# A change to a kernel

A Trainium2 kernel in raw Bass. Each change is traced through the code before it is run; then its result is given, and at the end why.

## The inputs

From the reference program:

~~~python
kernel_name = 'mk_decoder_preln_d1_seqx_r4_34b5cd'
~~~

The reference program's inputs, by name, type and shape:

~~~text
x: float32 [8, 512, 256]
ctx_768: float32 [8, 512, 192]
L0_attn_Wq: float32 [256, 512]
L0_attn_Wk: float32 [256, 512]
L0_attn_Wv: float32 [256, 512]
L0_attn_Wo: float32 [512, 256]
L0_xattn_Wq: float32 [256, 256]
L0_xattn_bq: float32 [256]
L0_xattn_Wk: float32 [192, 256]
L0_xattn_bk: float32 [256]
L0_xattn_Wv: float32 [192, 256]
L0_xattn_bv: float32 [256]
L0_xattn_Wo: float32 [256, 256]
L0_xattn_bo: float32 [256]
L0_ffn_Wr: float32 [256, 8]
L0_ffn_br: float32 [8]
L0_ffn_W_up: float32 [4, 256, 682]
L0_ffn_b_up: float32 [4, 682]
L0_ffn_W_down: float32 [8, 682, 256]
L0_ffn_b_down: float32 [8, 256]
~~~

## The kernel

This version passes the check below. Parts that the changes do not touch are left out, as marked.

~~~python
from contextlib import ExitStack
import concourse.bass as bass
from concourse import mybir
F32, BF16, F16 = mybir.dt.float32, mybir.dt.bfloat16, mybir.dt.float16
U32, I32 = mybir.dt.uint32, mybir.dt.int32
ALU = mybir.AluOpType
ACT = mybir.ActivationFunctionType
AX = mybir.AxisListType
P = 128
SHIFT_UNIT = 64.0
MASKED = -1.0e30
LN_EPS = 1e-5
RSQRT_BITS = float(0x5F3759DF)
NEWTON_STEPS = 3
NEWTON_OPS = 4 * NEWTON_STEPS
# ... lines 16 to 21 stand in the diff
    dve.tensor_scalar(v, var, LN_EPS, None, ALU.add).then_inc(semaphore, 1)
    dve.wait_ge(semaphore, before + 1)
    dve.tensor_scalar(y.bitcast(U32), v.bitcast(U32), 1, None, ALU.logical_shift_right).then_inc(semaphore, 1)
    dve.tensor_scalar(neg_half, v, -0.5, None, ALU.mult).then_inc(semaphore, 1)
    dve.wait_ge(semaphore, before + 3)
    dve.tensor_scalar(y.bitcast(I32), y.bitcast(I32), -1.0, RSQRT_BITS, ALU.mult, ALU.add).then_inc(semaphore, 1)
def newton(pool, y, neg_half, one_half, t, semaphore, before):
    n = before
    for _ in range(NEWTON_STEPS):
        for out, in0, in1, op in ((t, y, y, ALU.mult), (t, t, neg_half, ALU.mult), (t, t, one_half, ALU.add),
                                  (y, y, t, ALU.mult)):
            pool.tensor_tensor(out, in0, in1, op).then_inc(semaphore, 1)
            n = n + 1
            pool.wait_ge(semaphore, n)
# ... lines 36 to 44 stand in the diff
        for b in range(batches):
# ... lines 46 to 55 stand in the diff
    def prologue(self):
# ... lines 57 to 75 stand in the diff
            out += [("tr", i) for i in range(4 if self.cross else 2)]
        return out
    def at(self, section, *key):
        if isinstance(section, (str, int)):
            return self.table[(section,) + key]
        bank, one = self.table[(1,) + key]
        again, two = self.table[(2,) + key]
        assert bank == again
        return bank, section * (two - one) + (2 * one - two)
def attention(nc, stack, name, cross, x, src, weights, consts):
    B, NT, C = x.shape[1], x.shape[2], x.shape[3]
    last_batch = B - 1
    CD = 16 if cross else 32
    CK = src.shape[-1]
    KT = [(0, P), (1, CK - P)]
    NV = 16 * CD
    SCALE = 0.25
    WID = [512] * 4 if cross else [512, 384, 256, 128]
    Q0 = [512 - w for w in WID]
# ... lines 95 to 101 stand in the diff
    PER_UNIT = 16 * RESTACKS
    PROJECTED = projected_after(cross)
    WEIGHTS = 4 * TILES + (16 if cross else 3)
    ident, mask_qk, mask_kq, ident_b = consts["ident"], consts["mask_qk"], consts["mask_kq"], consts["ident_b"]
    def sb(n, shape, dt=F32):
        return stack.enter_context(nc.sbuf_tensor(f"{name}_{n}", shape, dt))
    def ps(n, shape):
        return stack.enter_context(nc.psum_tensor(f"{name}_{n}", shape, F32))
    def sem(n):
        return stack.enter_context(nc.semaphore(f"{name}_{n}"))
    wq = sb("wq", [P, 2, 16 * CD])
    wk = sb("wk", [P, 2, 16 * CD])
    wv = sb("wv", [P, 2, NV])
    wo = sb("wo", [P, 4, C])
# ... lines 116 to 122 left out
    qh, ql, kh, kl = (sb(n, [P, TILES, 512], F16) for n in ("qh", "ql", "kh", "kl"))
    qs = sb("qs", [P, 4, 4, 512], F16)
    ks = sb("ks", [P, 4, 4, 512], F16)
    rowmax = sb("rowmax", [P, 2, 16])
    shift_h = sb("shift_h", [16, 2, P], F16)
# ... lines 128 to 150 stand in the diff
    ln_stats, ln_aggr, ln_rstd, xn_ready = sem("ln_stats"), sem("ln_aggr"), sem("ln_rstd"), sem("xn_ready")
    hi_ready = sem("hi_ready")
    restacked = {w: [sem(f"{w}_restacked{g}") for g in range(4)] for w in "qk"}
# ... lines 154 to 161 stand in the diff
    def turns(b, g):
        return 2 * b + g // 2
    def wait(eng, semaphore, value):
        if not isinstance(value, int) or value > 0:
            eng.wait_ge(semaphore, value)
    def fill(eng, use):
        bank, n = use
        wait(eng, free[bank], n)
        return work[bank]
    def filled(eng, use):
        bank, n = use
        eng.wait_ge(full[bank], n + 1)
        return work[bank]
    def freed(eng, use):
        eng.wait_ge(free[use[0]], use[1] + 1)
    N_TR = 4 if cross else 2
    def last_transposes(b, section):
        if isinstance(b, int) and b == 0:
            return [banks.at("pro", "tr", i) for i in range(N_TR)]
# ... lines 181 to 186 stand in the diff
            to = dst[SPLIT * s:SPLIT * s + SPLIT, g, :, :]
            for r in range(32 // CD):
                row = 32 * g + CD * r
                eng.dma_start(to if CD == 32 else to.rearrange("p (t r) n -> p r t n", t=2)[:, r],
                              part[row:row + CD, :, :]).then_inc(restacked[what][g], 16)
    def steps(eng, emit, prologue, epilogue):
        prologue()
        for g in range(4):
            emit(0, g, True, False)
        with eng.Fori(1, last_batch) as b:
            for g in range(4):
                emit(b, g, False, False)
        for g in range(4):
            emit(last_batch, g, False, True)
        epilogue()
    block = stack.enter_context(nc.Block())
    @block.sync
    def _(sp):
        if not cross:
            sp.dma_start(x[:, 0, :, :], src[0].rearrange("(t p) c -> p t c", p=P)).then_inc(first_loaded, 16)
        for w_sb, w, tiles in ((wq, weights["Wq"], [(0, P), (1, P)]), (wk, weights["Wk"], KT)):
            for t, rows in tiles:
                columns = w[t * P:t * P + rows, :].rearrange("p (g m k) -> p m g k", g=4, k=32)
                for m in range(TILES):
                    sp.dma_start(w_sb[0:rows, t, m * P:(m + 1) * P].rearrange("p (g k) -> p g k", g=4), columns[:, m])\
                      .then_inc(weights_loaded, 16)
# ... lines 213 to 219 stand in the diff
            for b_sb, w in ((bq, weights["bq"]), (bk, weights["bk"])):
                for g in range(4):
                    sp.dma_start(b_sb[32 * g:32 * g + 32, :], w[64 * g:64 * g + 64].rearrange("(t k) -> k t", t=2),
                                 allow_slow_non_contiguous=True).then_inc(weights_loaded, 16)
            sp.dma_start(bv[:, :], weights["bv"].rearrange("(a n) -> a n", a=1).to_broadcast([P, NV])).then_inc(weights_loaded, 16)
            sp.dma_start(bo[:, :], weights["bo"].rearrange("(a n) -> a n", a=1).to_broadcast([P, C])).then_inc(weights_loaded, 16)
        else:
            sp.dma_start(wo[:, :, :], weights["Wo"].rearrange("(g p) n -> p g n", p=P)).then_inc(weights_loaded, 16)
        def load_context(b):
            if not (isinstance(b, int) and b == 0):
                transposed(sp, b - 1)
            sp.dma_start(ctx_in[:, :, 0:CK], src[b].rearrange("(t p) c -> p t c", p=P)).then_inc(src_loaded, 16)
        def place_shift(b, g, section, key):
            freed(sp, banks.at(section, *key, "mt"))
            for r, part in enumerate((shift_h, shift_l)):
                sp.dma_start(qs[SHIFT_ROW + r:SHIFT_ROW + r + 1, g, :, :].rearrange("p j (i c) -> p (j i) c", c=P),
                             part[:, g % 2, :]).then_inc(shift_placed[g % 2], 16)
# ... lines 237 to 268 stand in the diff
            for b in range(1, B):
                wait(pool, src_loaded, 16 * (b - 1))
                pool.dma_start(x[:, b, :, :], src[b].rearrange("(t p) c -> p t c", p=P)).then_inc(src_loaded, 16)
        pool.memset(qs[:, :, :, :], 0.0).then_inc(consts_set, 1)
        pool.memset(ks[:, :, :, :], 0.0).then_inc(consts_set, 1)
        pool.wait_ge(consts_set, 2)
        pool.memset(ks[SHIFT_ROW:SHIFT_ROW + 2, :, :, :], SHIFT_UNIT).then_inc(consts_set, 1)
# ... lines 276 to 281 stand in the diff
            pool.memset(val[:, :, :, CD:], 1.0).then_inc(consts_set, 1)
            pool.wait_ge(weights_loaded, 16 * WEIGHTS)
        def deviations(b):
# ... lines 285 to 291 left out
        def prologue():
            deviations(0)
        def emit(b, g, first, last):
# ... lines 295 to 298 left out
    def _(pe):
        def transposes(b, section, g):
            pe.wait_ge(xn_ready, 4 * b + 4)
            for c in range(2):
                use = banks.at(section, *g, "tr", c)
                dst = fill(pe, use)
                for i in range(NT):
                    ins = pe.transpose(dst[:, i * P:(i + 1) * P], xn[:, i, c * P:(c + 1) * P], ident[:, :])
                ins.then_inc(full[use[0]], 1)
            if cross:
                pe.wait_ge(src_loaded, 16 * b + 16)
                for c, rows in KT:
                    use = banks.at(section, *g, "tr", 2 + c)
                    dst = fill(pe, use)
                    for i in range(NT):
                        ins = pe.transpose(dst[:, i * P:(i + 1) * P], ctx_in[:, i, c * P:(c + 1) * P], ident[:, :])
                    ins.then_inc(full[use[0]], 1)
        def project(b, tile, section, key):
            if tile == 0:
                for use in last_transposes(b, section)[-2:]:
                    freed(pe, use)
            for what, w in (("q", wq), ("k", wk)):
                use = banks.at(section, *key, what, tile)
                dst = fill(pe, use)
                tiles = KT if what == "k" else [(0, P), (1, P)]
                act = kvT if what == "k" else xnT
                for t, rows in tiles:
# ... lines 326 to 337 stand in the diff
                                start=True, stop=cross)
                if not cross:
                    ins = pe.matmul(dst[:, i * P:w], ident_b[:, :], mask_qk[:, :], start=False, stop=True)
# ... lines 341 to 348 stand in the diff
                pe.wait_ge(shift_placed[g % 2], SHIFT_DMA * turns(b, g) + SHIFT_DMA)
            wait(pe, exp_done, 8 * unit(b, g) + 2 * j + half - 1)
            for kb in (2 * half, 2 * half + 1):
                at = OFF[kb] - 1024 * half
                dst = score[half][:, at:at + WID[kb]]
                ins = pe.matmul(dst, ks[0:STACK, g, j, kb * P:(kb + 1) * P], qs[0:STACK, g, j, Q0[kb]:512],
                                start=True, stop=cross)
                if not cross:
                    ins = pe.matmul(score[half][:, at:at + P], ident_b[:, :], mask_kq[:, :], start=False, stop=True)
            ins.then_inc(scores_ready, 1)
        def weigh(b, g, kb, section=None):
# ... lines 360 to 366 stand in the diff
            cols = slice(Q0[kb], 512)
            for j in range(4):
                lhs = val[:, kb, 4 * g + j, :] if cross else val[:, kb, (4 * g + j) * CD:(4 * g + j + 1) * CD]
                ins = pe.matmul(out_ps[32 * j:32 * j + 32, cols], lhs, probs[:, g % 2, j, OFF[kb]:OFF[kb] + WID[kb]],
                                start=kb == 0, stop=kb == 3, tile_position=(0, 32 * j))
            if kb == 3 and cross:
                ins.then_inc(pv_done, 1)
        def add_up(b, g, kb):
            for j in range(4):
                ins = pe.matmul(sum_ps[32 * j:32 * j + 32, Q0[kb]:512], consts["ones"][:, 0:32],
                                probs[:, g % 2, j, OFF[kb]:OFF[kb] + WID[kb]],
# ... lines 378 to 388 stand in the diff
                dst = fill(pe, use)
                tiles = (2 * n, 2 * n + 1) if cross else (n,)
                for m, i in enumerate(tiles):
                    for t, rows in KT:
# ... lines 393 to 400 stand in the diff
                for m in range(2):
                    i = 2 * n + m
                    for g in range(4):
                        ins = pe.matmul(dst[:, m * C:(m + 1) * C], attT[:, g, i * P:(i + 1) * P], wo[:, g, :],
                                        start=g == 0, stop=g == 3)
# ... lines 406 to 426 stand in the diff
                if begun:
                    weigh(*ahead(b, g, -1), j, b)
# ... lines 429 to 442 stand in the diff
                transposes(b + 1, b, (g,))
        def epilogue():
            for kb in range(4):
# ... lines 446 to 454 stand in the diff
        def high_parts(b, tile, section, key):
            if tile == 0 and not (isinstance(b, int) and b == 0):
                for r in restacked.values():
                    act.wait_ge(r[3], PER_UNIT * b)
            for what, dst in (("q", qh), ("k", kh)):
                use = banks.at(section, *key, what, tile)
                ps_ = filled(act, use)
                if cross:
                    bias = (bq if what == "q" else bk)[:, tile:tile + 1]
# ... lines 464 to 486 stand in the diff
            for n in range(V_USES):
                use = banks.at(section, g, "v", n)
                ps_ = filled(act, use)
                act.activation(val[:, n, :], ps_[:, :], ACT.Copy).then_inc(free[use[0]], 1)
        def keep_transposed(b, section, g):
            for c in range(4 if cross else 2):
                use = banks.at(section, *g, "tr", c)
                ps_ = filled(act, use)
                dst, rows = (xnT, P) if c < 2 else (ctxT, KT[c - 2][1])
                act.activation(dst[0:rows, c % 2, :], ps_[0:rows, :], ACT.Copy).then_inc(free[use[0]], 1)
        def prologue():
            if cross:
                act.wait_ge(weights_loaded, 16 * WEIGHTS)
            keep_transposed(0, "pro", ())
            for t in range(TILES):
# ... lines 502 to 522 stand in the diff
        def statistics(b):
            if not cross:
                if isinstance(b, int) and b == 0:
# ... lines 526 to 536 left out
        def layer_norm(b):
            dve.wait_ge(ln_rstd, NEWTON_OPS * b + NEWTON_OPS)
            if not (isinstance(b, int) and b == 0):
                transposed(dve, b - 1)
            for i in range(NT):
                dve.tensor_scalar(xn[:, i, :], x[:, b, i, :], meanvar[:, i, 0:1], rstd[:, i:i + 1],
                                  ALU.subtract, ALU.mult).then_inc(xn_ready, 1)
        def low_parts(b, tile, section, key):
            for m, (what, hi, lo) in enumerate((("q", qh, ql), ("k", kh, kl))):
                use = banks.at(section, *key, what, tile)
                dve.wait_ge(hi_ready, 2 * (TILES * b + tile) + m + 1)
                if cross:
                    bias = (bq if what == "q" else bk)[:, tile:tile + 1]
                    ins = dve.scalar_tensor_tensor(out=lo[:, tile, :], in0=work[use[0]][:, :], scalar=bias,
                                                   in1=hi[:, tile, :], op0=ALU.add, op1=ALU.subtract)
# ... lines 552 to 560 stand in the diff
                ins.then_inc(free[use[0]], 1)
        def shift_low(b, g, section, key):
            use = banks.at(section, *key, "mt")
# ... lines 564 to 580 stand in the diff
                use = banks.at(section, g, "v", n)
                ps_ = filled(dve, use)
                for m in range(2):
                    ins = dve.tensor_tensor(val[:, 2 * n + m, :, 0:CD],
                                            ps_[:, m * NV:(m + 1) * NV].rearrange("p (h d) -> p h d", h=16),
                                            bv[:, :].rearrange("p (h d) -> p h d", h=16), ALU.add)
                ins.then_inc(free[use[0]], 1)
        def residual(b, section, key):
            if cross:
                dve.wait_ge(bo_added, b + 1)
            for n in range(2):
                use = banks.at(section, *key, "wo", n)
                ps_ = filled(dve, use)
                xs = x[:, b, 2 * n:2 * n + 2, :].rearrange("p t c -> p (t c)")
                dve.tensor_tensor(xs, xs, ps_[:, :], ALU.add).then_inc(free[use[0]], 1)
        def prologue():
# ... lines 597 to 599 left out
            layer_norm(0)
            for t in range(TILES):
                low_parts(0, t, "pro", ())
# ... lines 603 to 629 stand in the diff
    B, NT, C = x.shape[1], x.shape[2], x.shape[3]
    T = B * NT
    E = a["L0_ffn_W_down"].shape[0]
# ... lines 633 to 636 left out
    Q = CAP // P
# ... lines 638 to 641 left out
    HI, LO = CAP // 32, 32
    BITS = 30
    outer = stack
    rows = nc.dram_tensor("token_rows", [T * P, ROW], F32).ap()
    def sb(n, shape, dt=F32, s=None):
        return (s or outer).enter_context(nc.sbuf_tensor("ffn_" + n, shape, dt))
    def sem(n):
        return outer.enter_context(nc.semaphore("ffn_" + n))
# ... lines 650 to 653 left out
    ident = sb("ident", [P, P])
    mid = sb("mid", [P, FT, CAP])
    down_cleared, up_loaded, down_loaded = sem("down_cleared"), sem("up_loaded"), sem("down_loaded")
    DOWN_DMAS = 3 * E
    UP_DMAS = 2 + GROUPS
    x_stored, rows_stored, gates_stored = sem("x_stored"), sem("rows_stored"), sem("gates_stored")
    with ExitStack() as s:
# ... lines 661 to 670 left out
        ones_b, before = sb2("ones_b", [P, P], BF16), sb2("before", [P, P], BF16)
# ... lines 672 to 677 left out
        count, need = sb2("count", [P, E]), sb2("need", [P, E])
# ... lines 679 to 692 left out
        consts_made, const_steps, router_loaded = sem("consts_made"), sem("const_steps"), sem("router_loaded")
        ln_stats, ln_aggr, ln_guess, ln_rstd, xn_ready = (sem(n) for n in ("ln_stats", "ln_aggr", "ln_guess", "ln_rstd", "xn_ready"))
        turned, turned_kept, logits_done, logits_kept = (sem(n) for n in ("turned", "turned_kept", "logits_done", "logits_kept"))
        chain, shifted, exps_done, gates_ready = (sem(n) for n in ("chain", "shifted", "exps_done", "gates_ready"))
        over_ready, over_counted, search, mask_ready, mask_counted = (
            sem(n) for n in ("over_ready", "over_counted", "search", "mask_ready", "mask_counted"))
        picks_ready, picked, folded_ready, idx_turned, idx_ready = (
            sem(n) for n in ("picks_ready", "picked", "folded_ready", "idx_turned", "idx_ready"))
        with nc.Block() as block:
            @block.sync
            def _(sp):
# ... lines 704 to 729 left out
                sp.wait_ge(x_stored, 16 * B)
                sp.wait_ge(rows_stored, 16 * B)
                sp.wait_ge(gates_stored, 16)
            @block.gpsimd
            def _(pool):
# ... lines 735 to 742 left out
                step(pool.affine_select(out=ident[:, :], in_=ident[:, :], compare_op=ALU.not_equal, fill=1.0, base=0,
                                        pattern=[[-1, P]], channel_multiplier=1))
                step(pool.memset(ones_b[:, :], 1.0))
                step(pool.memset(before[:, :], 1.0))
                step(pool.affine_select(out=before[:, :], in_=before[:, :], compare_op=ALU.is_gt, fill=0.0, base=0,
                                        pattern=[[1, P]], channel_multiplier=-1))
                step(pool.memset(diag[:, :, :], 1.0))
                step(pool.affine_select(out=diag[:, :, :], in_=diag[:, :, :], compare_op=ALU.is_ge, fill=0.0, base=0,
                                        pattern=[[-HI, E], [0, LO]], channel_multiplier=1))
                step(pool.affine_select(out=diag[:, :, :], in_=diag[:, :, :], compare_op=ALU.is_ge, fill=0.0, base=HI - 1,
                                        pattern=[[HI, E], [0, LO]], channel_multiplier=-1))
# ... lines 754 to 768 left out
            def _(dve):
# ... lines 770 to 783 left out
                with dve.Fori(0, B) as b:
                    for i in range(NT):
                        dve.tensor_scalar(xn[:, b, i, :], x[:, b, i, :], meanvar[:, 4 * b + i, 0:1],
                                          rstd[:, bass.ds(4 * b + i, 1)], ALU.subtract, ALU.mult).then_inc(xn_ready, 1)
# ... lines 788 to 792 left out
                dve.wait_ge(logits_kept, B)
                step(dve.tensor_reduce(red[:, :], logits[:, :, :], AX.X, ALU.max))
                dve.tensor_tensor(logits[:, :, :], logits[:, :, :], red[:, :].unsqueeze(2).broadcast_to([P, T, E]),
                                  ALU.subtract).then_inc(shifted, 1)
# ... lines 797 to 799 left out
                dve.tensor_tensor(gates[:, :, :], logits[:, :, :], red[:, :].unsqueeze(2).broadcast_to([P, T, E]),
                                  ALU.mult).then_inc(gates_ready, 1)
# ... lines 802 to 806 left out
                with dve.Fori(0, BITS) as k:
# ... lines 808 to 817 left out
                    dve.scalar_tensor_tensor(out=trial[:, :], in0=count[:, :], scalar=float(CAP), in1=trial[:, :],
                                             op0=ALU.is_ge, op1=ALU.mult).then_inc(search, 1)
# ... lines 820 to 839 left out
                dve.tensor_scalar(over[:, :, :], sel[:, :, :], 1.0, None, ALU.mult).then_inc(mask_ready, 1)
# ... lines 841 to 849 left out
                dve.wait_ge(rows_stored, 16 * B)
# ... lines 851 to 868 left out
            def _(act):
                with act.Fori(0, B) as b:
                    for c in range(2):
                        act.wait_ge(turned, 2 * b + c + 1)
                        act.activation(xT[:, c, :], turn_ps[c][:, :], ACT.Copy).then_inc(turned_kept, 1)
                act.wait_ge(shifted, 1)
                act.activation(logits[:, :, :], logits[:, :, :], ACT.Exp).then_inc(exps_done, 1)
            @block.tensor
            def _(pe):
# ... lines 878 to 917 left out
                pe.transpose(idxT_ps[0:LO, 0:P], folded[:, :], ident[:, :]).then_inc(idx_turned, 1)
    taken = [sb(f"taken{i}", [P, Q, ROW]) for i in range(2)]
    takenT = sb("takenT", [P, 2, CAP])
    made = [sb(f"made{i}", [P, Q, C]) for i in range(2)]
# ... lines 922 to 924 left out
    gathered = [sem(f"gathered{i}") for i in range(2)]
    added, turned2, turned2_kept, up_done, silu_done, down_done, made_ready = (
        sem("e_" + n) for n in ("added", "turned", "turned_kept", "up_done", "silu_done", "down_done", "made_ready"))
    out_rows = out.rearrange("b n c -> (b n) c")
    with nc.Block() as block:
        @block.gpsimd
        def _(pool):
# ... lines 932 to 940 left out
            for e in range(E):
# ... lines 942 to 945 left out
                for q in range(Q):
                    pool.wait_ge(made_ready, Q * e + q + 1)
                    pool.indirect_dma_start(
                        out=out_rows, out_offset=bass.IndirectOffsetOnAxis(ap=idx[:, e * Q + q:e * Q + q + 1], axis=0),
                        in_=made[e % 2][:, q, :], in_offset=None, compute_op=ALU.add).then_inc(added, 16)
            pool.wait_ge(added, 16 * Q * E)
        @block.tensor
        def _(pe):
            def turn(e):
# ... lines 955 to 1000 left out
        def _(dve):
# ... lines 1002 to 1007 left out
            for e in range(E):
# ... lines 1009 to 1012 left out
                for q in range(Q):
                    n = Q * e + q
                    dve.wait_ge(down_done, n + 1)
                    dve.tensor_scalar(made[e % 2][:, q, :], down_ps[n % 2][:, 0:C], taken[e % 2][:, q, C + e:C + e + 1],
                                      None, ALU.mult).then_inc(made_ready, 1)
# ... lines 1018 to 1024 stand in the diff
    with nc.Block() as block:
        @block.gpsimd
        def _(pool):
            for n, v in (("ident", 0.0), ("spread", 0.0), ("ident_b", 0.0), ("mask_qk", 0.0), ("mask_kq", 0.0),
                         ("ones", 1.0)):
                pool.memset(c[n][:, :], v).then_inc(cleared, 1)
            pool.wait_ge(cleared, 6)
            for n in ("ident", "ident_b"):
# ... lines 1033 to 1045 stand in the diff
    with ExitStack() as whole:
        x = whole.enter_context(nc.sbuf_tensor("x_sb", [P, B, N // P, C], F32))
        with ExitStack() as s:
            consts = make_consts(nc, s)
            with ExitStack() as phase:
                attention(nc, phase, "self", False, x, a["x"], {n: a["L0_attn_" + n] for n in ("Wq", "Wk", "Wv", "Wo")}, consts)
            if until >= 2:
                with ExitStack() as phase:
                    attention(nc, phase, "cross", True, x, a["ctx_768"],
                          {n: a["L0_xattn_" + n] for n in ("Wq", "Wk", "Wv", "Wo", "bq", "bk", "bv", "bo")}, consts)
        if until < 3:
            st = whole.enter_context(nc.semaphore("st"))
            with nc.Block() as block:
                @block.sync
                def _(sp):
                    for b in range(B):
                        sp.dma_start(out[b].rearrange("(t p) c -> p t c", p=P), x[:, b, :, :]).then_inc(st, 16)
                    sp.wait_ge(st, 16 * B)
# ... lines 1064 to 1085 left out
~~~

## The check

Each version is built for the chip and then run in the instruction-level simulator with its race detector on. The run must end, and the outputs must be finite and agree with the reference within bounds. A version can fail by a data race, a semaphore race, a deadlock, NaN or inf, wrong values, a read of memory that it has not written, or a refusal by the build. The simulator fills memory that was never written with NaN and refuses most reads of bytes that still belong to an earlier tile.

## Change 1, to the kernel above

~~~diff
--- before.py
+++ after.py
@@ -16,6 +16,7 @@
 SHIFT_ROW = 96
 STACK = 98
 SHIFT_DMA = 2 * 16
+RINV_SCALE = 1024.0
 def ahead(b, g, d):
     return b + (g + d) // 4, (g + d) % 4
 def guess(dve, y, v, neg_half, var, semaphore, before):
@@ -36,9 +37,9 @@
 def projected_after(cross):
     return [1, 3] if cross else [0, 1, 2, 3]
 class WorkBanks:
-    def __init__(self, cross, batches):
+    def __init__(self, cross, batches, banks):
         self.cross, self.batches = cross, batches
-        self.table, self.count = {}, [0, 0]
+        self.table, self.count = {}, [0] * banks
         self.turn = 0
         for key in self.prologue():
             self._add(("pro",) + key)
@@ -46,10 +47,10 @@
             for g in range(4):
                 for key in self.step(b, g):
                     self._add((b, g) + key)
-        for key in (("wo", 0), ("wo", 1)):
+        for key in (("sp", 0), ("sp", 1), ("wo", 0), ("wo", 1)):
             self._add(("epi",) + key)
     def _add(self, key):
-        bank = self.turn % 2
+        bank = self.turn % len(self.count)
         self.turn += 1
         self.table[key] = (bank, self.count[bank])
         self.count[bank] += 1
@@ -57,19 +58,27 @@
         out = [("tr", i) for i in range(4 if self.cross else 2)]
         for n in range(2 if self.cross else 4):
             out += [("q", n), ("k", n)]
-        return out + [("mx", j, i) for j in range(4) for i in range(4)] + [("mt",)]
+        return out + [("mx", j, i) for j in range(4) for i in range(4)] + [("mt",)] + [("mx", 4, i) for i in range(4)]
     def step(self, b, g):
         last = b == self.batches - 1
         out = []
         for j in range(4):
-            if not (last and g == 3):
-                out += [("mx", j, i) for i in range(4)]
-            if j == 0 and g == 1 and b >= 1:
+            head = (j + 1) % 4
+            if j < 3 and not (last and g == 3):
+                out += [("mx", head, i) for i in range(4)]
+            if j == 3:
+                if not (last and g >= 2):
+                    out += [("mx", 0, 0)]
+                if not (last and g == 3):
+                    out += [("mt",)]
+                if not (last and g >= 2):
+                    out += [("mx", 0, i) for i in range(1, 4)]
+            if j == 0 and g == 2 and b >= 1:
                 out += [("wo", 0), ("wo", 1)]
             if g == 1 and not last and j in projected_after(self.cross):
                 out += [("q", projected_after(self.cross).index(j)), ("k", projected_after(self.cross).index(j))]
-        if not (last and g == 3):
-            out += [("mt",)]
+        if b >= 1 or g >= 2:
+            out += [("sp",)]
         if g == 0:
             out += [("v", i) for i in range(2 if self.cross else 4)]
         if g == 0 and not last:
@@ -95,7 +104,8 @@
     OFF = [0, 512, 1024, 1536] if cross else [0, 512, 1024, 1280]
     EXP = [1024, 1024] if cross else [896, 384]
     SPLIT = CD
-    banks = WorkBanks(cross, B)
+    WORK = 3 if cross else 2
+    banks = WorkBanks(cross, B, WORK)
     V_USES = 2 if cross else 4
     TILES = 16 * CD // P
     RESTACKS = 3 * (2 if cross else 1)
@@ -128,23 +138,27 @@
     shift_l = sb("shift_l", [16, 2, P], F16)
     probs = sb("probs", [P, 2, 4, 2048])
     attT = sb("attT", [P, 4, 512])
-    rinv = sb("rinv", [P, 512])
+    raw = sb("raw", [P, 512])
+    sums_c, rinv_c = sb("sums_c", [P, 16]), sb("rinv_c", [P, 16])
+    rinv_cs = sb("rinv_cs", [P, 2, 16], F16)
+    rinv_rows = sb("rinv_rows", [P, 512], F16)
     if cross:
         ctx_in = sb("ctx_in", [P, NT, 2 * P])
         ctxT = sb("ctxT", [P, 2, 512])
         val = sb("val", [P, 4, 16, 32])
-        raw = sb("raw", [P, 512])
         bq, bk = sb("bq", [P, 2]), sb("bk", [P, 2])
         bv, bo = sb("bv", [P, NV]), sb("bo", [P, C])
     else:
         val = sb("val", [P, 4, NV])
+        sums = sb("sums", [P, 512])
     kvT = ctxT if cross else xnT
-    work = [ps("work0", [P, 512]), ps("work1", [P, 512])]
+    work = [ps(f"work{i}", [P, 512]) for i in range(WORK)]
     score = [ps("score0", [P, 1024]), ps("score1", [P, 1024])]
     out_ps = ps("out_ps", [P, 512])
-    sum_ps = ps("sum_ps", [P, 512])
-    full = [sem("work0_filled"), sem("work1_filled")]
-    free = [sem("work0_freed"), sem("work1_freed")]
+    if not cross:
+        sum_ps = ps("sum_ps", [P, 512])
+    full = [sem(f"work{i}_filled") for i in range(WORK)]
+    free = [sem(f"work{i}_freed") for i in range(WORK)]
     weights_loaded, consts_set = sem("weights_loaded"), sem("consts_set")
     first_loaded, src_loaded = sem("first_loaded"), sem("src_loaded")
     ln_guess = sem("ln_guess")
@@ -154,8 +168,8 @@
     shift_hi = sem("shift_hi")
     shift_placed = [sem("shift_placed0"), sem("shift_placed1")]
     scores_ready, exp_done = sem("scores_ready"), sem("exp_done")
-    pv_done, raw_ready, sums_ready = sem("pv_done"), sem("raw_ready"), sem("sums_ready")
-    rinv_ready, norm_done = sem("rinv_ready"), sem("norm_done")
+    pv_done, raw_ready, sums_moved = sem("pv_done"), sem("raw_ready"), sem("sums_moved")
+    rinv_steps, rinv_placed = sem("rinv_steps"), sem("rinv_placed")
     bo_added = sem("bo_added")
     def unit(b, g):
         return 4 * b + g
@@ -181,6 +195,10 @@
         return [banks.at(section, 0, "tr", i) for i in range(N_TR)]
     def transposed(eng, b):
         eng.wait_ge(hi_ready, 2 * TILES * b + 1)
+    def maxima_of(j, g, last):
+        if j < 3:
+            return None if last and g == 3 else (1, j + 1)
+        return None if last and g >= 2 else (2, 0)
     def restack(eng, what, g):
         dst, parts = (qs, (qh, qh, ql)) if what == "q" else (ks, (kh, kl, kh))
         for s, part in enumerate(parts):
@@ -213,7 +231,7 @@
         for t, rows in KT:
             sp.dma_start(wv[0:rows, t, :], weights["Wv"][t * P:t * P + rows, :]).then_inc(weights_loaded, 16)
         if cross:
-            sp.wait_ge(consts_set, 6)
+            sp.wait_ge(consts_set, 7)
             for j in range(4):
                 sp.dma_start(wo[32 * j:32 * j + CD, :, :], weights["Wo"].rearrange(
                     "(g j r) n -> j r g n", g=4, j=4)[j]).then_inc(weights_loaded, 16)
@@ -237,32 +255,53 @@
         def prologue():
             if cross:
                 load_context(0)
-            sp.wait_ge(consts_set, 4)
+            sp.wait_ge(consts_set, 5)
             freed(sp, banks.at("pro", "k", TILES - 1))
             for g in range(3):
-                for what in "qk":
-                    restack(sp, what, g)
+                restack(sp, "q", g)
+                restack(sp, "k", g)
             place_shift(0, 0, "pro", ())
+        def gather_sums(b, g):
+            sp.wait_ge(raw_ready, unit(b, g) + 1)
+            sp.dma_start(sums_c[:, :], raw[CD:P:32, :] if cross else sums[0:P:32, :]).then_inc(sums_moved, 16)
+        def place_reciprocals(b, g):
+            sp.wait_ge(rinv_steps, 3 * unit(b, g) + 3)
+            for part in range(2):
+                sp.dma_start(rinv_rows[4 * part:4 * part + 4, :], rinv_cs[:, part, :]).then_inc(rinv_placed, 16)
         def emit(b, g, first, last):
             u = unit(b, g)
+            summed = not (first and g < 2)
+            if summed:
+                gather_sums(*ahead(b, g, -2))
+            if cross and g == 0 and not last:
+                load_context(b + 1)
             if g == 0:
+                if not first:
+                    restack(sp, "k", 2)
                 wait(sp, scores_ready, 8 * u)
-                for what in "qk":
-                    restack(sp, what, 3)
-                if cross and not last:
-                    load_context(b + 1)
+                restack(sp, "q", 3)
             if g == 2 and not last:
                 freed(sp, banks.at(b, 1, "k", TILES - 1))
-                for slot in range(2):
-                    for what in "qk":
-                        restack(sp, what, slot)
+                restack(sp, "q", 0)
+                restack(sp, "k", 0)
+            if g == 3 and not last:
+                restack(sp, "k", 1)
+            if summed:
+                place_reciprocals(*ahead(b, g, -2))
             if g == 3 and not last:
                 sp.wait_ge(scores_ready, 8 * u)
-                for what in "qk":
-                    restack(sp, what, 2)
+                restack(sp, "q", 2)
             if not (last and g == 3):
                 place_shift(*ahead(b, g, 1), b, (g,))
-        steps(sp, emit, prologue, lambda: None)
+            if g == 0:
+                restack(sp, "k", 3)
+            if g == 2 and not last:
+                restack(sp, "q", 1)
+        def epilogue():
+            for g in (2, 3):
+                gather_sums(last_batch, g)
+                place_reciprocals(last_batch, g)
+        steps(sp, emit, prologue, epilogue)
     @block.gpsimd
     def _(pool):
         if not cross:
@@ -276,6 +315,8 @@
         pool.wait_ge(consts_set, 3)
         pool.memset(one_half[:, :], 1.5).then_inc(consts_set, 1)
         pool.wait_ge(consts_set, 4)
+        pool.memset(rinv_rows[:, :], 0.0).then_inc(consts_set, 1)
+        pool.wait_ge(consts_set, 5)
         if cross:
             pool.memset(ctx_in[:, :, CK:], 0.0).then_inc(consts_set, 1)
             pool.memset(wo[:, :, :], 0.0).then_inc(consts_set, 1)
@@ -326,12 +367,12 @@
                     ins = pe.matmul(dst[:, :], w[0:rows, t, tile * P:(tile + 1) * P], act[0:rows, t, :],
                                     start=t == 0, stop=t == 1)
                 ins.then_inc(full[use[0]], 1)
-        def maxima(b, g, j, section, key, tiles=range(4)):
+        def maxima(b, g, j, section, key, tiles=range(4), key_head=None):
             for i in tiles:
                 if j == 0 and i == 0:
                     for r in restacked.values():
                         pe.wait_ge(r[g], PER_UNIT * b + PER_UNIT)
-                use = banks.at(section, *key, "mx", j, i)
+                use = banks.at(section, *key, "mx", j if key_head is None else key_head, i)
                 dst = fill(pe, use)
                 w = 512 if cross else (i + 1) * P
                 ins = pe.matmul(dst[:, 0:w], qs[0:SHIFT_ROW, g, j, i * P:(i + 1) * P], ks[0:SHIFT_ROW, g, j, 0:w],
@@ -341,8 +382,10 @@
                 ins.then_inc(full[use[0]], 1)
         def turn_maxima(b, g, section, key):
             use = banks.at(section, *key, "mt")
+            last_maximum = banks.at(section, *key, "mx", 3, 3)
             dst = fill(pe, use)
-            freed(pe, banks.at(section, *key, "mx", 3, 3))
+            if use[0] != last_maximum[0]:
+                freed(pe, last_maximum)
             pe.transpose(dst[0:16, 0:P], rowmax[:, g % 2, :], ident[:, :]).then_inc(full[use[0]], 1)
         def scores(b, g, j, half):
             if j == 0 and half == 0:
@@ -360,7 +403,7 @@
             u = unit(b, g)
             if kb == 0:
                 pe.wait_ge(exp_done, 8 * u + 8)
-                wait(pe, raw_ready if cross else norm_done, u)
+                wait(pe, raw_ready, u)
                 if g == 0:
                     for n in (V_USES - 2, V_USES - 1):
                         freed(pe, banks.at(section, 0, "v", n))
@@ -378,11 +421,10 @@
                                 start=kb == 0, stop=kb == 3, tile_position=(0, 32 * j))
             if kb == 3:
                 ins.then_inc(pv_done, 1)
-        def spread_sums(b, g):
-            u = unit(b, g)
-            pe.wait_ge(raw_ready, u + 1)
-            wait(pe, norm_done, u)
-            pe.matmul(sum_ps[:, :], consts["spread"][:, :], raw[:, :], start=True, stop=True).then_inc(sums_ready, 1)
+        def spread(b, g, use):
+            pe.wait_ge(rinv_placed, 32 * unit(b, g) + 32)
+            dst = fill(pe, use)
+            pe.matmul(dst[:, :], consts["spread"][:, :], rinv_rows[:, :], start=True, stop=True).then_inc(full[use[0]], 1)
         def values(b, g, section):
             for n in range(V_USES):
                 use = banks.at(section, g, "v", n)
@@ -393,8 +435,8 @@
                         ins = pe.matmul(dst[:, m * NV:(m + 1) * NV], kvT[0:rows, t, i * P:(i + 1) * P],
                                         wv[0:rows, t, :], start=t == 0, stop=t == 1)
                 ins.then_inc(full[use[0]], 1)
-        def project_out(b, section, key):
-            pe.wait_ge(norm_done, 4 * b + 4)
+        def project_out(b, section, key, last_spread):
+            freed(pe, last_spread)
             for n in range(2):
                 use = banks.at(section, *key, "wo", n)
                 dst = fill(pe, use)
@@ -406,21 +448,25 @@
                 ins.then_inc(full[use[0]], 1)
         def prologue():
             pe.wait_ge(weights_loaded, 16 * WEIGHTS)
-            pe.wait_ge(consts_set, 7 if cross else 4)
+            pe.wait_ge(consts_set, 8 if cross else 5)
             transposes(0, "pro", ())
             for t in range(TILES):
                 project(0, t, "pro", ())
             for j in range(4):
                 maxima(0, 0, j, "pro", ())
             turn_maxima(0, 0, "pro", ())
+            maxima(0, 1, 0, "pro", (), key_head=4)
         def emit(b, g, first, last):
-            more, begun = not (last and g == 3), not (first and g == 0)
+            begun = not (first and g == 0)
             for j in range(4):
                 def tile(i):
-                    if more:
-                        maxima(*ahead(b, g, 1), j, b, (g,), (i,))
+                    if maxima_of(j, g, last):
+                        d, head = maxima_of(j, g, last)
+                        maxima(*ahead(b, g, d), head, b, (g,), (i,))
                 tile(0)
                 scores(b, g, j, 0)
+                if j == 3 and not (last and g == 3):
+                    turn_maxima(*ahead(b, g, 1), b, (g,))
                 tile(1)
                 scores(b, g, j, 1)
                 tile(2)
@@ -429,14 +475,12 @@
                 tile(3)
                 if begun and not cross:
                     add_up(*ahead(b, g, -1), j)
-                if j == 0 and g == 1 and not first:
-                    project_out(b - 1, b, (g,))
+                if j == 0 and g == 2 and not first:
+                    project_out(b - 1, b, (g,), banks.at(b, 1, "sp"))
                 if g == 1 and not last and j in PROJECTED:
                     project(b + 1, PROJECTED.index(j), b, (g,))
-            if more:
-                turn_maxima(*ahead(b, g, 1), b, (g,))
-            if cross and begun:
-                spread_sums(*ahead(b, g, -1))
+            if not (first and g < 2):
+                spread(*ahead(b, g, -2), banks.at(b, g, "sp"))
             if g == 0:
                 values(b, g, b)
             if g == 0 and not last:
@@ -446,9 +490,9 @@
                 weigh(last_batch, 3, kb)
                 if not cross:
                     add_up(last_batch, 3, kb)
-            if cross:
-                spread_sums(last_batch, 3)
-            project_out(last_batch, "epi", ())
+            for g in (2, 3):
+                spread(last_batch, g, banks.at("epi", "sp", g - 2))
+            project_out(last_batch, "epi", (), banks.at("epi", "sp", 1))
         steps(pe, emit, prologue, epilogue)
     @block.scalar
     def _(act):
@@ -464,23 +508,24 @@
                     act.activation(dst[:, tile, :], ps_[:, :], ACT.Identity, bias=bias).then_inc(hi_ready, 1)
                 else:
                     act.activation(dst[:, tile, :], ps_[:, :], ACT.Copy).then_inc(hi_ready, 1)
-        def exps(b, g, j):
+        def exps(b, g, j, half):
             u = unit(b, g)
-            if j == 0:
+            if j == 0 and half == 0:
                 wait(act, pv_done, u - 1)
-            for half in range(2):
-                act.wait_ge(scores_ready, 8 * u + 2 * j + half + 1)
-                act.activation(probs[:, g % 2, j, 1024 * half:1024 * half + EXP[half]], score[half][:, 0:EXP[half]],
-                               ACT.Exp, scale=SCALE).then_inc(exp_done, 1)
+            act.wait_ge(scores_ready, 8 * u + 2 * j + half + 1)
+            act.activation(probs[:, g % 2, j, 1024 * half:1024 * half + EXP[half]], score[half][:, 0:EXP[half]],
+                           ACT.Exp, scale=SCALE).then_inc(exp_done, 1)
         def shift_high(b, g, section, key):
             use = banks.at(section, *key, "mt")
             ps_ = filled(act, use)
             wait(act, shift_placed[g % 2], SHIFT_DMA * turns(b, g))
             act.activation(shift_h[:, g % 2, :], ps_[0:16, 0:P], ACT.Copy, scale=-1.0 / SHIFT_UNIT).then_inc(shift_hi, 1)
-        def copy_raw(b, g):
-            u = unit(b, g)
-            act.wait_ge(pv_done, u + 1)
-            wait(act, norm_done, u)
+        def copy_raw(b, g, spread_before=None):
+            act.wait_ge(pv_done, unit(b, g) + 1)
+            if spread_before:
+                freed(act, spread_before)
+            if not cross:
+                act.activation(sums[:, :], sum_ps[:, :], ACT.Copy)
             act.activation(raw[:, :], out_ps[:, :], ACT.Copy).then_inc(raw_ready, 1)
         def keep_values(b, g, section):
             wait(act, pv_done, 4 * b)
@@ -502,21 +547,23 @@
                 high_parts(0, t, "pro", ())
             shift_high(0, 0, "pro", ())
         def emit(b, g, first, last):
+            if not (first and g < 2):
+                before = ahead(b, g, -1)
+                copy_raw(*ahead(b, g, -2), None if first and g == 2 else banks.at(*before, "sp"))
             for j in range(4):
-                exps(b, g, j)
+                exps(b, g, j, 0)
+                if j == 3 and not (last and g == 3):
+                    shift_high(*ahead(b, g, 1), b, (g,))
+                exps(b, g, j, 1)
                 if g == 1 and not last and j in PROJECTED:
                     high_parts(b + 1, PROJECTED.index(j), b, (g,))
-            if not (last and g == 3):
-                shift_high(*ahead(b, g, 1), b, (g,))
-            if cross and not (first and g == 0):
-                copy_raw(*ahead(b, g, -1))
             if g == 0 and not cross:
                 keep_values(b, g, b)
             if g == 0 and not last:
                 keep_transposed(b + 1, b, (g,))
         def epilogue():
-            if cross:
-                copy_raw(last_batch, 3)
+            copy_raw(last_batch, 2, banks.at(last_batch, 3, "sp"))
+            copy_raw(last_batch, 3, banks.at("epi", "sp", 0))
         steps(act, emit, prologue, epilogue)
     @block.vector
     def _(dve):
@@ -552,9 +599,9 @@
                 else:
                     ins = dve.tensor_tensor(lo[:, tile, :], work[use[0]][:, :], hi[:, tile, :], ALU.subtract)
                 ins.then_inc(free[use[0]], 1)
-        def maxima(b, g, j, section, key):
-            for i in range(4):
-                use = banks.at(section, *key, "mx", j, i)
+        def maxima(b, g, j, section, key, tiles=range(4), key_head=None):
+            for i in tiles:
+                use = banks.at(section, *key, "mx", j if key_head is None else key_head, i)
                 ps_ = filled(dve, use)
                 w = 512 if cross else (i + 1) * P
                 ins = dve.tensor_reduce(rowmax[:, g % 2, 4 * j + i:4 * j + i + 1], ps_[:, 0:w], AX.X, ALU.max)
@@ -564,17 +611,18 @@
             dve.wait_ge(shift_hi, unit(b, g) + 1)
             dve.scalar_tensor_tensor(out=shift_l[:, g % 2, :], in0=work[use[0]][0:16, 0:P], scalar=-1.0 / SHIFT_UNIT,
                                      in1=shift_h[:, g % 2, :], op0=ALU.mult, op1=ALU.subtract).then_inc(free[use[0]], 1)
-        def normalise(b, g, section=None):
+        def reciprocals(b, g):
             u = unit(b, g)
-            if cross:
-                dve.wait_ge(sums_ready, u + 1)
-            else:
-                dve.wait_ge(pv_done, u + 1)
-            dve.reciprocal(rinv[:, :], sum_ps[:, :]).then_inc(rinv_ready, 1)
-            dve.wait_ge(rinv_ready, u + 1)
-            if g == 0 and not (isinstance(b, int) and b == 0):
-                filled(dve, banks.at(section, 1, "wo", 1))
-            dve.tensor_tensor(attT[:, g, :], (raw if cross else out_ps)[:, :], rinv[:, :], ALU.mult).then_inc(norm_done, 1)
+            dve.wait_ge(sums_moved, 16 * u + 16)
+            dve.reciprocal(rinv_c[:, :], sums_c[:, :]).then_inc(rinv_steps, 1)
+            dve.wait_ge(rinv_steps, 3 * u + 1)
+            dve.tensor_scalar(rinv_cs[:, 0, :], rinv_c[:, :], RINV_SCALE, None, ALU.mult).then_inc(rinv_steps, 1)
+            dve.wait_ge(rinv_steps, 3 * u + 2)
+            dve.scalar_tensor_tensor(out=rinv_cs[:, 1, :], in0=rinv_c[:, :], scalar=RINV_SCALE, in1=rinv_cs[:, 0, :],
+                                     op0=ALU.mult, op1=ALU.subtract).then_inc(rinv_steps, 1)
+        def normalise(b, g, use):
+            ps_ = filled(dve, use)
+            dve.tensor_tensor(attT[:, g, :], raw[:, :], ps_[:, :], ALU.mult).then_inc(free[use[0]], 1)
         def keep_values(b, g, section):
             wait(dve, pv_done, 4 * b)
             for n in range(V_USES):
@@ -603,27 +651,35 @@
             for j in range(4):
                 maxima(0, 0, j, "pro", ())
             shift_low(0, 0, "pro", ())
+            maxima(0, 1, 0, "pro", (), key_head=4)
         def emit(b, g, first, last):
-            more = not (last and g == 3)
             if g == 0 and not last:
                 statistics(b + 1)
             for j in range(4):
-                if more:
-                    maxima(*ahead(b, g, 1), j, b, (g,))
-                if j == 0 and g == 1 and not first:
+                def some(tiles):
+                    if maxima_of(j, g, last):
+                        d, head = maxima_of(j, g, last)
+                        maxima(*ahead(b, g, d), head, b, (g,), tiles)
+                some((0,))
+                if j == 3 and not (last and g == 3):
+                    shift_low(*ahead(b, g, 1), b, (g,))
+                some((1, 2, 3))
+                if j == 0 and g == 2 and not first:
                     residual(b - 1, b, (g,))
+                if j == 1 and g == 0 and not last:
+                    layer_norm(b + 1)
+                if j == 1 and not (first and g < 2):
+                    reciprocals(*ahead(b, g, -2))
                 if g == 1 and not last and j in PROJECTED:
                     low_parts(b + 1, PROJECTED.index(j), b, (g,))
-                if j == 1 and g == 0 and not last:
-                    layer_norm(b + 1)
-            if more:
-                shift_low(*ahead(b, g, 1), b, (g,))
-            if not (first and g == 0):
-                normalise(*ahead(b, g, -1), b)
+            if not (first and g < 2):
+                normalise(*ahead(b, g, -2), banks.at(b, g, "sp"))
             if g == 0 and cross:
                 keep_values(b, g, b)
         def epilogue():
-            normalise(last_batch, 3)
+            for g in (2, 3):
+                reciprocals(last_batch, g)
+                normalise(last_batch, g, banks.at("epi", "sp", g - 2))
             residual(last_batch, "epi", ())
         steps(dve, emit, prologue, epilogue)
 def expert_choice(nc, stack, x, a, out):
@@ -1018,7 +1074,7 @@
 def make_consts(nc, stack):
     def sb(n, shape, dt=F32):
         return stack.enter_context(nc.sbuf_tensor(n, shape, dt))
-    c = {"ident": sb("ident", [P, P]), "ones": sb("ones", [P, P]), "spread": sb("spread", [P, P]),
+    c = {"ident": sb("ident", [P, P]), "ones": sb("ones", [P, P]), "spread": sb("spread", [P, P], F16),
          "ident_b": sb("ident_b", [P, P], BF16), "mask_qk": sb("mask_qk", [P, P], BF16),
          "mask_kq": sb("mask_kq", [P, P], BF16)}
     cleared, made = stack.enter_context(nc.semaphore("cleared")), stack.enter_context(nc.semaphore("made"))
@@ -1033,13 +1089,15 @@
                 pool.affine_select(out=c[n][:, :], in_=c[n][:, :], compare_op=ALU.not_equal, fill=1.0, base=0,
                                    pattern=[[-1, P]], channel_multiplier=1).then_inc(made, 1)
             s = c["spread"][:, :].rearrange("p (j m) -> p j m", j=4)
-            pool.affine_select(out=s, in_=s, compare_op=ALU.not_equal, fill=1.0, base=-16,
-                               pattern=[[-32, 4], [0, 32]], channel_multiplier=1).then_inc(made, 1)
+            for n, base in enumerate((0, -4)):
+                pool.affine_select(out=s, in_=s, compare_op=ALU.not_equal, fill=1.0 / RINV_SCALE, base=base,
+                                   pattern=[[-1, 4], [0, 32]], channel_multiplier=1).then_inc(made, 1)
+                pool.wait_ge(made, 3 + n)
             pool.affine_select(out=c["mask_qk"][:, :], in_=c["mask_qk"][:, :], compare_op=ALU.is_ge, fill=MASKED,
                                base=0, pattern=[[-1, P]], channel_multiplier=1).then_inc(made, 1)
             pool.affine_select(out=c["mask_kq"][:, :], in_=c["mask_kq"][:, :], compare_op=ALU.is_ge, fill=MASKED,
                                base=0, pattern=[[1, P]], channel_multiplier=-1).then_inc(made, 1)
-            pool.wait_ge(made, 5)
+            pool.wait_ge(made, 6)
     return c
 def decoder_block(nc, a, out, until=3):
     B, N, C = a["x"].shape
~~~

### Trace

1. The hunks in order.
 - `RINV_SCALE`; `WorkBanks` takes a bank count, adds `sp` uses, moves `wo` to g==2 and `mt` into j==3, and runs head 0 of the next-but-one unit at j==3.
 - `WORK` is 3 in cross, 2 in self. New tiles: `raw` in both, `sums`, `sums_c`, `rinv_c`, `rinv_cs`, `rinv_rows`. `sum_ps` is self only. New semaphores: `sums_moved`, `rinv_steps`, `rinv_placed`, and in cross `work2_filled`, `work2_freed`.
 - SP: `gather_sums`, `place_reciprocals`, a reordered `restack`, consts counts 5/7. Pool: memset of `rinv_rows`.
 - PE: `maxima` with `key_head`, a moved `turn_maxima`, `spread`, a moved `project_out`.
 - ACT: `exps` per half, `copy_raw` two units behind. DVE: `reciprocals`, `normalise` two behind.
 - `make_consts`: `spread` in F16, two selects, `made` to 6.

2. PSUM space. Cross: 3 work + 2×2 score + 1 out = 8 banks. Self: 2 + 4 + 1 + 1 = 8. Both fit exactly. SBUF in self grows by about 3 KiB (`raw`, `sums`, `rinv_rows` in, `rinv` out); the total cannot be formed from the printed lines.

3. Does `assert bank == again` hold? A middle batch in self uses 64 mx + 4 mt + 2 wo + 8 q/k + 4 sp + 4 v + 2 tr = 88, divisible by 2. In cross it is 64+4+2+4+4+2+4 = 84 = 3×28. Banks repeat in both.

4. Does table order equal PE order? PE at j==3: `tile(0)`, scores, `turn_maxima`, `tile(1)` onward; the table has mx(0,0), mt, mx(0,1..3). After j==0 at g==2 comes wo, at g==1 q/k, then sp, v, tr. The prologue ends mt, then mx 4. At (last,2), j==3 has only mt; at (last,3) there is only sp. The epilogue is sp0, sp1, wo0, wo1. All agree, with DVE and ACT consuming the same keys.

5. ACT asks `banks.at(*before, "sp")` with section b-1 inside `Fori`, so section 0 is extrapolated at b=1. Is (0,3,sp) on the line although batch 0 lacks two sp and two wo uses? Between (0,3,sp) and (1,3,sp) lies the whole of batch 1, a full 88 or 84, so `2*one - two` is the true count.

6. `turn_maxima` skips `freed` when banks match. In self mt follows mx(3,3) by two uses, hence the same bank, and `fill` waits for a count of n that includes that use. In cross the banks differ and `freed` runs. `rowmax` slot g%2 gets head 0 of u+2 during step u; its reader, the transpose of u, precedes on PE the matmul that DVE waits on through `filled`.

7. `raw`, `sums` and `out_ps`. At step u ACT copies unit u-2 after `pv_done` u-1 and after sp of step u-1 is freed, which is `normalise` of u-3. Thus the last reader of `raw` is done; the gather DMA is done too, since `normalise` follows spread, `rinv_placed`, `rinv_steps`, `sums_moved`. PE `weigh` of u-1 waits `raw_ready` u-1, so `out_ps` and `sum_ps` are copied before being overwritten. The `sums` copy has no increment, but ACT is strict FIFO per the Trainium skill's TensorE page, and the later `raw` copy carries `raw_ready`. No bank conflict follows.

8. The DMA semaphores: could unit u+1's increments satisfy a wait for u? The Trainium skill's DMA page warns that two in-flight DMAs sharing a semaphore can do that. Place(u+1) requires raw_ready of u+1, which requires sp of u freed, which requires PE to have passed `rinv_placed` 32u+32. Gather(u+1) hangs on the same chain. The two parts of one unit are awaited together as 32. `rinv_rows`, `rinv_cs` and `sums_c` are protected by the same chain.

9. The `restack` moves, middle batch.
 - q0,k0 at (b,2): `gather_sums(b,0)` implies pv_done, hence exps and scores of (b,0), are complete.
 - q1 at the end of (b,2): `place_shift` waited for mt of step (b,2), issued on PE after all scores of (b,1), and PE completes matmuls in order.
 - k1 at (b,3): gathered (b,1). q2: `scores_ready` 8u. k2 at (b+1,0): after that same wait. q3 and k3: `scores_ready` 8u.
 - `qh`/`kh` overwriting waits only on `r[3]`; k2's read is covered because PE waited `r[2]` in step (b,0), before the projection that ACT waits to be filled.

10. Deadlock. Head 0 of (b+1,0) at PE (b,2) j==3 needs q0,k0, issued before any wait on step (b,2)'s mt. Head 0 of (b,2) at (b,0) j==3 needs k2, issued before `place_shift(b,1)`. Head 0 of (b,3) needs k3 from the end of SP (b,0). `reciprocals` at DVE j==1 needs ACT's copy at its step start, which needs PE's previous step (`pv_done`) and DVE's previous step only. mt is freed by DVE after `shift_hi`, which ACT reaches after scores (3,0), already issued. In the epilogue: copy 2, gather, place, spread 2, normalise 2, copy 3; no cycle.

11. `attT`. The removed `filled(wo,1)` guarded group 0. Now `normalise(b,0)` falls at the end of (b,2), after `residual(b-1)` in DVE order, which waited for wo 1. `project_out` waits for `banks.at(b,1,"sp")`, which is unit (b-1,3).

12. Numbers. `raw[16:128:32]` is 4×512 = 2048 elements, as is `[128,16]`; the reverse DMA keeps the order. `spread[p]` is 2^-10 for p=j and p=4+j, exact in F16, so the product is (hi+lo)/1024. Sums of about 1 to 512 give scaled reciprocals of 2 to 1024, inside F16. `sums` rows and rows 16+32j do hold the sums. The unequal shapes are DMA patterns of equal count; whether the builder takes them is not printed.

13. Constants. `made`: 2, then 3, 4, then masks 5, 6, all waited. `consts_set`: 5 after `rinv_rows`; cross reaches 7 after `wo` and 8 after `val`. `rinv_rows` rows 8 and up are zero before PE reads. `normalise` has one PSUM input.

14. No fault was found. The riskiest new access is ACT overwriting `raw`/`sums`, closed by `freed(act, spread_before)`; the residual doubt is the reshaping DMAs at build. The forecast is a pass.

Verdict before the run: it passes the check (chance of passing: 83 in 100).

### Result

The version passed the check.

## Why change 1 passed

A near version deadlocked:

~~~text
DeadlockException: Deadlock detected!
simulate(): machine quiescent with 24 timeline(s) still parked — deadlock:
  core 0 I-3988: parked on SemWait { wait: SyncWait { sync_type: semaphore, id: 139, ant_name: Some("cross_work1_freed"), wait_mode: sem_ge_imm, wait_value: Some(23), wait_reg: None }, receive_overhead_ns: 0 }
  core 0 I-4333: parked on SemWait { wait: SyncWait { sync_type: semaphore, id: 145, ant_name: Some("cross_ln_guess"), wait_mode: sem_ge_reg, wait_value: None, wait_reg: Some("Pool_tmp_4330") }, receive_overhead_ns: 35 }
[cut]
~~~

From that version to this one:

~~~diff
--- before.py
+++ after.py
@@ -274,4 +274,6 @@
             if summed:
                 gather_sums(*ahead(b, g, -2))
+            if cross and g == 0 and not last:
+                load_context(b + 1)
             if g == 0:
                 if not first:
@@ -296,6 +298,4 @@
             if g == 2 and not last:
                 restack(sp, "q", 1)
-            if cross and g == 1 and not last:
-                load_context(b + 1)
         def epilogue():
             for g in (2, 3):
~~~

The riskiest place is SP's order around the cross context load. At the end of step (b,0) PE runs `transposes(b + 1, b, (g,))`, which stops at `pe.wait_ge(src_loaded, 16 * b + 16)` with b+1 as its argument. SP must therefore issue `load_context(b + 1)` before any wait that needs PE's step (b,1). Here `if cross and g == 0 and not last:` comes before (b,0)'s `place_shift`, and its own `transposed(sp, b)` is met in step (b-1,1) (in the prologue for b=0).

The near version loads at the end of g == 1, behind `place_shift(*ahead(b, g, 1), b, (g,))`. That waits for the `mt` use of step (b,1), which PE cannot issue while parked at the end of (b,0).

The message fits by count. Cross has 29 prologue uses and 23 in step (0,0); `mt` of (0,1) is use index 67, so bank 1, n = 22, and `freed` waits for 23. That is `cross_work1_freed` at 23, an immediate because batch 0 is peeled. The message does not name the engine; SP is likely. Pool's `cross_ln_guess` wait is likely downstream.

The kernel before the change also loaded inside g == 0, before `place_shift`. The rule comes from the code: a load must not queue behind a wait that needs the load's consumer.

The trace in hindsight. The forecast was right, but step 10, the deadlock check, followed only the restacks, reciprocals, `mt` and the epilogue. It never tested `load_context` against PE's `src_loaded` wait, and step 1 does not mention that this load moved.

Step 6 is false in "In self mt follows mx(3,3) by two uses, hence the same bank": in the prologue and at (last,2) the distance is one, so the banks differ and `freed` runs; at g == 1 of every batch but the last, `q` and `k` make it four. Its conclusion stands.

The pass settles step 14's doubt about the reshaping DMAs at build. Step 7 takes completion of the `sums` copy from strict FIFO; the simulator accepted it, but a chip was not run.

To carry over. When a load moves within an in-order queue, list each wait ahead of it there and check that none needs an engine already parked on that load; include loads that the diff only shifts by a few lines.
